# A change to a kernel

A Trainium2 kernel in Tile for eight cores. Each change is traced through the code before it is run; then its result is given, and at the end why.

## The inputs

From the reference program:

~~~python
kernel_name = 'mk_adj_resnorm_d2_adj_r2_7d6f2f'
~~~

The reference program's inputs, by name, type and shape, before any split over the cores:

~~~text
x: bfloat16 [2048, 512]
adj: bfloat16 [2048, 2048]
L0_gnn_W_seq: bfloat16 [512, 512]
L0_gnn_a1: bfloat16 [32]
L0_gnn_a2: bfloat16 [32]
L0_gnn_W_out: bfloat16 [512, 512]
L0_gnn_b_out: bfloat16 [512]
L1_gnn_W: bfloat16 [8, 512, 64]
L1_gnn_a1: bfloat16 [8, 64]
L1_gnn_a2: bfloat16 [8, 64]
L1_gnn_W1: bfloat16 [256, 512]
L1_gnn_b1: bfloat16 [256]
L1_gnn_W2: bfloat16 [128, 256]
L1_gnn_b2: bfloat16 [128]
L1_gnn_W3: bfloat16 [256, 128]
L1_gnn_b3: bfloat16 [256]
L1_gnn_W4: bfloat16 [512, 256]
L1_gnn_b4: bfloat16 [512]
~~~

## The kernel

This version passes the check below.

~~~python
import contextlib
import concourse.bass as bass
import concourse.tile as tile
from concourse import mybir
from concourse.masks import make_identity
from concourse.kernels.custom_comms.mesh import tile_mesh_alltoall_device
from concourse.kernels.custom_comms.subchip_allgather import get_dma_mask_from_physical
from concourse.libnrt import PhysicalAddress
from concourse.replica_groups import logical_to_physical_core_id
BF = mybir.dt.bfloat16
F32 = mybir.dt.float32
A = mybir.AluOpType
AF = mybir.ActivationFunctionType
COMPUTE = {
    mybir.EngineType.PE, mybir.EngineType.DVE, mybir.EngineType.Activation, mybir.EngineType.Pool,
}
GROUPS = [list(range(8))]
N = 2048
D = 512
NT = N // 128
CLAMP = 40.0
EPS = 1e-5
PLAN0 = (
    "D0 A2 D5 D1 D8 P0 xS0 M1 xS1 D3 E1 xS2 M5 xS3 M8 E5 A6 P2 E0 M3 E8 A10 D4 E3 M6 A12 "
    "D13 E6 P10 D9 E2 M13 A7 M12 E13 M9 A14 E12 P4 E10 M7 E9 A15 M14 E7 D16 E14 A20 D11 D17 P16 E4 "
    "M11 A23 M20 E11 M17 A21 E20 D19 P15 E17 E16 D25 A18 M21 M19 E21 A26 M18 E19 P23 E15 M25 E18 A29 M26 E25 "
    "D22 A24 E26 xV D28 P29 E23 M22 A27 xW M24 E22 M28 E24 xY A30 M27 E28 E29 D31 E27 M30 M31 E30 E31 "
)
PLAN1 = (
    "A1 D2 D6 M2 A0 P1 M6 E2 D11 A8 E6 D9 M11 A3 M8 E11 P0 E1 M9 A4 E8 D7 E9 D14 A5 D10 "
    "M4 P3 E0 A12 M14 E4 M5 E14 A13 M12 E5 P7 M10 E3 E12 M13 E10 D15 E13 M15 E7 E15 "
)
def input_shard_spec():
    return {"x": (("core_a", "core_b", "hbm"), None)}
def kernel(tc, ins, outs):
    nc = tc.nc
    out = outs[0]
    with (
        tc.sbuf_pool(name="const", bufs=1) as cp,
        tc.sbuf_pool(name="work", bufs=1) as wp,
        tc.sbuf_pool(name="ring", bufs=4) as rp,
        tc.psum_pool(name="acc", bufs=1) as ap_,
        tc.psum_pool(name="ps", bufs=4) as pp,
    ):
        ident = cp.tile([128, 128], BF, name="ident")
        x_sb = cp.tile([128, 2, D], BF, name="x_sb")
        w0 = cp.tile([128, 4, D], BF, name="w0")
        wo = cp.tile([128, 4, D], BF, name="wo")
        w1g = cp.tile([128, 4, 8, 64], BF, name="w1g")
        m1t = cp.tile([128, 4, 256], BF, name="m1t")
        m2t = cp.tile([128, 2, 128], BF, name="m2t")
        m3t = cp.tile([128, 1, 256], BF, name="m3t")
        m4t = cp.tile([128, 2, 512], BF, name="m4t")
        adjT = cp.tile([128, NT, N], BF, name="adjT")
        av1 = cp.tile([128, 2, 4], BF, name="av1")
        bo = cp.tile([1, D], BF, name="bo")
        b4 = cp.tile([1, D], BF, name="b4")
        b123 = cp.tile([128, 5], BF, name="b123")
        bias = cp.tile([128, 5], F32, name="bias")
        ones = cp.tile([1, 128], BF, name="ones")
        col1 = cp.tile([128, 1], BF, name="col1")
        wz = cp.tile([128, 512], BF, name="wz")
        nc.vector.memset(wz[:], 0.0)
        make_identity(nc, ident[:])
        nc.vector.memset(ones[:], 1.0)
        nc.vector.memset(col1[:], 1.0)
        def warm(n, after=None):
            src = wz[:] if after is None else after
            t = pp.tile([128, 512], F32, name="warm", tag="warm", bufs=1)
            for _ in range(n):
                nc.tensor.matmul(t[:], lhsT=wz[:, 0:128], rhs=src, start=True, stop=True, skip_group_check=True)
        warm(12)
        arow = cp.tile([1, 2, 32], BF, name="arow")
        for i, nm in enumerate(("L0_gnn_a1", "L0_gnn_a2")):
            nc.scalar.dma_start(arow[:, i, :], ins[nm][:].unsqueeze(0))
        nc.scalar.preload_act_table_set("natural_log_exp_and_others")
        def adj_load(j0, j1):
            nc.sync.dma_start_transpose(adjT[:, j0:j1, :], ins["adj"][:, j0 * 128 : j1 * 128])
        def late_loads():
            for kt in range(4):
                nc.sync.dma_start(
                    w1g[:, kt], ins["L1_gnn_W"][:, kt * 128 : kt * 128 + 128, :].rearrange("h p d -> p h d")
                )
            with nc.allow_non_contiguous_dma(reason="small vectors"):
                for i, nm in enumerate(("L1_gnn_a1", "L1_gnn_a2")):
                    nc.sync.dma_start(av1[:, i], ins[nm][:, :].flatten().rearrange("(q p) -> p q", p=128))
                nc.sync.dma_start(b123[:, 0:2], ins["L1_gnn_b1"][:].rearrange("(m p) -> p m", p=128))
                nc.sync.dma_start(b123[:, 2:3], ins["L1_gnn_b2"][:].unsqueeze(1))
                nc.sync.dma_start(b123[:, 3:5], ins["L1_gnn_b3"][:].rearrange("(m p) -> p m", p=128))
            nc.sync.dma_start(wo[:], ins["L0_gnn_W_out"][:, :].rearrange("(k p) f -> p k f", p=128))
            nc.sync.dma_start(bo[:], ins["L0_gnn_b_out"][:].unsqueeze(0))
            nc.sync.dma_start(b4[:], ins["L1_gnn_b4"][:].unsqueeze(0))
        ab0 = cp.tile([128, 4, 32], BF, name="ab0")
        ab1 = cp.tile([128, 4, 16], BF, name="ab1")
        sel = cp.tile([128, 2, 128], BF, name="sel")
        epsc = cp.tile([128, 1], F32, name="epsc")
        nc.vector.memset(sel[:], 0.0)
        for i in range(2):
            for g in range(4):
                o = (g // 2) * 4 + 2 * i + g % 2
                nc.vector.memset(sel[32 * g : 32 * g + 32, i, o : o + 121 : 40], 1.0)
        nc.vector.memset(ab1[:], 0.0)
        nc.vector.memset(epsc[:], EPS)
        f1 = ab1[:].rearrange("p a b -> p (a b)")
        def early_vectors(arow):
            arep = cp.tile([1, 2, 4, 32], BF, name="arep")
            nc.vector.tensor_copy(arep[:], arow[:].unsqueeze(2).to_broadcast([1, 2, 4, 32]))
            ac = pp.tile([128, 2], F32, name="ac", tag="ps")
            for i in range(2):
                nc.tensor.matmul(
                    ac[:, i : i + 1], lhsT=arep[:, i].rearrange("p a b -> p (a b)"), rhs=ones[:, 0:1],
                    start=True, stop=True,
                )
            acs = cp.tile([128, 2], F32, name="acs")
            nc.vector.tensor_copy(acs[:], ac[:])
            t0 = cp.tile([128, 128], BF, name="abt")
            nc.vector.tensor_scalar(t0[:], sel[:, 0, :], acs[:, 0:1], None, A.mult)
            nc.vector.scalar_tensor_tensor(
                ab0[:].rearrange("p a b -> p (a b)"), sel[:, 1, :], acs[:, 1:2], t0[:], A.mult, A.add
            )
        def late_vectors():
            nc.vector.tensor_copy(bias[:], b123[:])
            for i in range(2):
                for g in range(2):
                    o = 2 * g + i
                    nc.vector.tensor_copy(f1[64 * g : 64 * g + 64, o : o + 61 : 20], av1[64 * g : 64 * g + 64, i, :])
        def transpose_weight(w, name):
            wT = wp.tile([128, 4, D], BF, name=name + "T", tag="wT")
            for q in range(4):
                t = pp.tile([128, 4, 128], BF, name="tp", tag="ps")
                for kt in range(4):
                    nc.tensor.transpose(t[:, kt, :], w[:, kt, q * 128 : q * 128 + 128], ident[:])
                cpy = nc.vector.tensor_copy if q % 2 == 0 else nc.scalar.copy
                cpy(wT[:, q, :], t[:].rearrange("p a b -> p (a b)"))
            return wT
        def fold_sums(wT, ab, ncol):
            ps = pp.tile([128, 4, ncol], F32, name="fold", tag="ps")
            for kt in range(4):
                for q in range(4):
                    nc.tensor.matmul(
                        ps[:, kt, :], lhsT=wT[:, q, kt * 128 : kt * 128 + 128], rhs=ab[:, q, :],
                        start=(q == 0), stop=(q == 3),
                    )
            return ps
        def fold_copy(ps, ncol, name):
            wa = cp.tile([128, 4, ncol], BF, name=name + "A")
            nc.vector.tensor_copy(wa[:], ps[:])
            return wa
        def fold(wT, ab, ncol, name):
            return fold_copy(fold_sums(wT, ab, ncol), ncol, name)
        def transpose_rows(src, name, evac=None):
            dst = wp.tile([128, 4, 2, 128], BF, name=name, tag="tr", bufs=2)
            for rb in range(2):
                t = pp.tile([128, 4, 128], BF, name="tp", tag="ps")
                for k in range(4):
                    nc.tensor.transpose(t[:, k, :], src(rb, k), ident[:])
                if evac is not None:
                    evac(dst[:, :, rb, :], t[:])
                elif rb == 0:
                    nc.vector.tensor_copy(dst[:, :, rb, :], t[:])
                else:
                    nc.scalar.copy(dst[:, :, rb, :], t[:])
            return dst
        def project(xT, w, get_wa, nh, name):
            width = 32 + 2 * nh
            snd = wp.tile([128, 8, 2, width], F32, name=name + "snd", tag="snd")
            rcv = cp.tile([128, 8, 2, width], F32, name=name + "rcv")
            sb = snd[:].rearrange("p s b w -> p (s b w)").bitcast(BF).rearrange("p (s b w) -> p s b w", s=8, b=2)
            wa = None
            for rb in range(2):
                ps = pp.tile([128, D], F32, name="proj", tag="ps")
                for k in range(4):
                    nc.tensor.matmul(ps[:], lhsT=xT[:, k, rb, :], rhs=w[:, k, :], start=(k == 0), stop=(k == 3))
                v = ps[:].rearrange("p (s c) -> p s c", s=8)
                if rb == 0:
                    nc.vector.tensor_copy(sb[:, :, rb, 0:64], v)
                    wa = get_wa()
                else:
                    nc.scalar.copy(sb[:, :, rb, 0:64], v)
            ss = pp.tile([128, 2, 8, 2 * nh], F32, name="score", tag="ps")
            for rb in range(2):
                for k in range(4):
                    nc.tensor.matmul(ss[:, rb], lhsT=xT[:, k, rb, :], rhs=wa[:, k, :], start=(k == 0), stop=(k == 3))
            nc.vector.tensor_copy(snd[:, :, :, 32:].rearrange("p s b w -> p b s w"), ss[:])
            tile_mesh_alltoall_device(
                tc,
                rcv[:].rearrange("p r b w -> p r (b w)"),
                snd[:].rearrange("p r b w -> p r (b w)"),
                replica_groups=GROUPS,
            )
            return rcv, sb
        def out_of_range(s2, nh, name):
            mx = wp.tile([128, 2], F32, name=name + "mx")
            bad = wp.tile([128, 1], BF, name=name + "bad")
            cnt = wp.tile([1, 1], mybir.dt.int32, name=name + "cnt")
            s2v = s2.rearrange("p j h -> p h j")
            nc.vector.tensor_reduce(mx[:, 0:1], s2v, mybir.AxisListType.XY, A.max)
            nc.vector.tensor_reduce(mx[:, 1:2], s2v, mybir.AxisListType.XY, A.min)
            nc.vector.tensor_scalar(mx[:, 1:2], mx[:, 1:2], -1.0, mx[:, 0:1], A.mult, A.max)
            nc.vector.tensor_scalar(bad[:], mx[:, 0:1], mx[:, 1:2], CLAMP, A.max, A.is_gt)
            t = pp.tile([1, 1], F32, name="cnt", tag="ps")
            nc.tensor.matmul(t[:], lhsT=bad[:], rhs=col1[:], start=True, stop=True)
            nc.vector.tensor_copy(cnt[:], t[:])
            return nc.values_load(cnt[:], min_val=0, max_val=128)
        def attend_true_max(rcv, nh, dh, layer, hid, name):
            r32 = rcv[:].rearrange("p r b w -> p (r b) w")
            rbf = rcv[:].rearrange("p r b w -> p (r b w)").bitcast(BF).rearrange("p (j w) -> p j w", j=NT)
            s1 = r32[:, :, 32 : 32 + nh]
            s2 = r32[:, :, 32 + nh : 32 + 2 * nh]
            big = 65500.0 if layer == 0 else 9e15
            at = (lambda h: bass.ds(h, 1)) if nh > 1 else (lambda h: slice(0, 1))
            parts = [wp.tile([128, NT], BF, name=name + "sp%d" % i) for i in range(3)]
            rest = wp.tile([128, NT], F32, name=name + "rest")
            s1h = wp.tile([128, NT], F32, name=name + "s1h")
            seq = wp.tile([128, NT, dh], BF, name=name + "seq")
            with tc.For_i(0, nh, 1) if nh > 1 else contextlib.nullcontext(0) as h:
                nc.vector.tensor_copy(rest[:].unsqueeze(2), s2[:, :, at(h)])
                nc.vector.tensor_copy(s1h[:].unsqueeze(2), s1[:, :, at(h)])
                nc.vector.tensor_copy(
                    seq[:], rbf[:, :, bass.ds(h * dh, dh)] if nh > 1 else rbf[:, :, 0:dh]
                )
                for i in range(3):
                    nc.vector.tensor_copy(parts[i][:], rest[:])
                    if i < 2:
                        nc.vector.tensor_tensor(rest[:], rest[:], parts[i][:], A.subtract)
                S2 = [rp.tile([128, 1024], F32, name="S2" + name, tag="ep", bufs=3) for _ in range(2)]
                for c in range(4):
                    ub = pp.tile([128, 512], F32, name="ub", tag="ps")
                    for j in range(4):
                        for i in range(3):
                            nc.tensor.matmul(
                                ub[:, j * 128 : j * 128 + 128],
                                lhsT=parts[i][:, 4 * c + j : 4 * c + j + 1].to_broadcast([128, 128]),
                                rhs=ident[:], start=(i == 0), stop=(i == 2),
                            )
                    nc.vector.tensor_copy(S2[c // 2][:, c % 2 * 512 : c % 2 * 512 + 512], ub[:])
                with tc.For_i(0, NT, 1) as it:
                    an = rp.tile([128, N], BF, name="t" + name, tag="e", bufs=8)
                    nc.sync.dma_start(an[:], ins["adj"][bass.ds(it * 128, 128), :])
                    m = wp.tile([128, 7], F32, name="fm", tag="fm")
                    nc.vector.tensor_copy(m[:, 6:7], s1h[:, bass.ds(it, 1)])
                    es = []
                    for c in range(2):
                        e = rp.tile([128, 1024], F32, name="t" + name, tag="e", bufs=8)
                        f = rp.tile([128, 1024], F32, name="t" + name, tag="e", bufs=8)
                        ac = an[:, c * 1024 : c * 1024 + 1024]
                        nc.vector.tensor_scalar(f[:], S2[c][:], m[:, 6:7], None, A.add)
                        nc.vector.scalar_tensor_tensor(e[:], f[:], 0.2, f[:], A.mult, A.max)
                        if layer:
                            nc.vector.tensor_scalar(f[:], ac, 0.0, None, A.is_gt)
                            nc.vector.tensor_scalar(f[:], f[:], big, -big, A.mult, A.add)
                        else:
                            nc.vector.tensor_scalar(f[:], ac, big, -big, A.mult, A.add)
                        nc.vector.tensor_tensor(e[:], e[:], f[:], A.add)
                        nc.vector.tensor_reduce(m[:, c : c + 1], e[:], mybir.AxisListType.X, A.max)
                        es.append(e)
                    nc.vector.tensor_scalar(m[:, 0:1], m[:, 0:1], m[:, 1:2], -1.0, A.max, A.mult)
                    p = rp.tile([128, N], BF, name="e" + name, tag="e", bufs=8)
                    for c in range(2):
                        nc.scalar.activation(
                            p[:, c * 1024 : c * 1024 + 1024], es[c][:], AF.Exp, bias=m[:, 0:1], accum_out=m[:, 2 + c : 3 + c]
                        )
                    nc.vector.tensor_tensor(m[:, 4:5], m[:, 2:3], m[:, 3:4], A.add)
                    nc.vector.reciprocal(m[:, 5:6], m[:, 4:5])
                    pT = rp.tile([128, NT, 128], BF, name="e" + name, tag="ep", bufs=3)
                    for q in range(4):
                        t = pp.tile([128, 4, 128], BF, name="tp", tag="ps")
                        for k in range(4):
                            jt = 4 * q + k
                            nc.tensor.transpose(t[:, k, :], p[:, jt * 128 : jt * 128 + 128], ident[:])
                        nc.vector.tensor_copy(pT[:, 4 * q : 4 * q + 4, :], t[:])
                    o = pp.tile([128, dh], F32, name="fo", tag="ps")
                    for jt in range(NT):
                        nc.tensor.matmul(
                            o[:], lhsT=pT[:, jt, :], rhs=seq[:, jt, :], start=(jt == 0), stop=(jt == NT - 1)
                        )
                    nc.vector.tensor_scalar(hid[:, bass.ds(it, 1), at(h), :], o[:].unsqueeze(1).unsqueeze(1), m[:, 5:6], None, A.mult)
        def attend(rcv, nh, dh, plan, hid, hr, name, nwarm, hooks=None, closing=None):
            r32 = rcv[:].rearrange("p r b w -> p (r b) w")
            rbf = rcv[:].rearrange("p r b w -> p (r b w)").bitcast(BF).rearrange("p (j w) -> p j w", j=NT)
            s1 = r32[:, :, 32 : 32 + nh]
            s2 = r32[:, :, 32 + nh : 32 + 2 * nh]
            s12c = wp.tile([128, NT, 2 * nh], F32, name=name + "s12c")
            ucol = wp.tile([128, NT, nh], BF, name=name + "ucol")
            wcol = wp.tile([128, NT, nh], F32, name=name + "wcol")
            nwcol = wp.tile([128, NT, nh], F32, name=name + "nwcol")
            es2 = wp.tile([128, NT, nh], F32, name=name + "es2")
            el2 = wp.tile([128, NT, nh], F32, name=name + "el2")
            V = wp.tile([128, NT, nh, dh + 1], BF, name=name + "V", tag="V")
            L = wp.tile([128, NT, nh, dh + 1], BF, name=name + "L", tag="L")
            U = [wp.tile([128, N], BF, name=name + "U%d" % h, tag="U%d" % h) for h in range(nh)]
            s12 = r32[:, :, 32 : 32 + 2 * nh]
            nc.vector.tensor_scalar(s12c[:], s12, CLAMP, -CLAMP, A.min, A.max)
            s1c, s2c = s12c[:, :, 0:nh], s12c[:, :, nh : 2 * nh]
            nc.scalar.activation(ucol[:], s1c, AF.Exp, scale=0.8)
            nc.scalar.activation(wcol[:], s2c, AF.Exp, scale=-0.8)
            nc.vector.tensor_scalar(nwcol[:], wcol[:], -1.0, None, A.mult)
            nc.scalar.activation(es2[:], s2c, AF.Exp)
            nc.scalar.activation(el2[:], s2c, AF.Exp, scale=0.2)
            thirds = ((0, 8, nc.vector.tensor_copy), (8, 12, nc.scalar.copy), (12, 16, nc.vector.tensor_copy))
            halves = ((0, 8, nc.vector.tensor_copy), (8, 16, nc.scalar.copy))
            for h in range(nh):
                for j0, j1, cpy in halves if h else thirds:
                    ub = pp.tile([128, (j1 - j0) * 128], BF, name="ub", tag="ps")
                    for j in range(j0, j1):
                        nc.tensor.transpose(
                            ub[:, (j - j0) * 128 : (j - j0) * 128 + 128],
                            ucol[:, j, h : h + 1].to_broadcast([128, 128]), ident[:],
                        )
                    cpy(U[h][:, j0 * 128 : j1 * 128], ub[:])
            for dst, f in ((V, es2), (L, el2)):
                nc.gpsimd.tensor_tensor(
                    dst[:, :, :, 0:dh], rbf[:, :, 0:64].rearrange("p j (h d) -> p j h d", h=nh),
                    f[:].unsqueeze(3).to_broadcast([128, NT, nh, dh]), A.mult,
                )
                nc.gpsimd.tensor_copy(dst[:, :, :, dh : dh + 1], f[:].unsqueeze(3))
            far = out_of_range(s2, nh, name)
            acc = ap_.tile([128, 3, 512], F32, name="acc", tag="acc")
            cell = nh * (dh + 1)
            per = 7 if nh == 2 else 6
            started = set()
            def accumulate(lhs, rhs, h, last):
                for ib in range(NT):
                    b, c = divmod(ib, per)
                    o = c * cell + h * (dh + 1)
                    nc.tensor.matmul(
                        acc[:, b, o : o + dh + 1], lhsT=lhs[:, ib * 128 : ib * 128 + 128], rhs=rhs,
                        start=b not in started, stop=last, skip_group_check=True,
                    )
                    started.add(b)
            tokens = plan.split()
            units = {}
            pool_last = [int(t[1:]) for t in tokens if t[0] == "P"][-1]
            with tc.manual_schedule(engines=COMPUTE):
                for pos, token in enumerate(tokens):
                    if token[0] == "x":
                        hooks[token]()
                        continue
                    op, k = token[0], int(token[1:])
                    jt, h = divmod(k, nh)
                    if op in "AD":
                        tag, bufs = ("ep", 3) if "P%d" % k in tokens else ("e", 8)
                        e = units[k] = rp.tile([128, N], BF, name=tag + name, tag=tag, bufs=bufs)
                        if op == "A":
                            nc.scalar.activation(e[:], U[h][:], AF.Relu, bias=nwcol[:, jt, h : h + 1])
                        else:
                            nc.vector.tensor_scalar(e[:], U[h][:], wcol[:, jt, h : h + 1], None, A.max)
                    elif op in "MP":
                        eng = nc.gpsimd if op == "P" else nc.vector
                        eng.tensor_tensor(units[k][:], units[k][:], adjT[:, jt, :], A.mult)
                        if k == pool_last:
                            nc.gpsimd.memset(hr[:, 0, 0, 0:1], 0.0)
                    else:
                        if "A%d" % k in tokens:
                            accumulate(adjT[:, jt, :], L[:, jt, h, :], h, False)
                        accumulate(units[k], V[:, jt, h, :], h, pos == len(tokens) - 1)
                if closing is not None:
                    closing()
                warm(nwarm, units[int(tokens[-1][1:])][:, 0:512])
                vs, recs = [], []
                for b in range(3):
                    n = min(per, NT - per * b)
                    v = acc[:, b, 0 : n * cell].rearrange("p (i h d) -> p i h d", i=n, h=nh)
                    rec = wp.tile([128, per, nh, 1], F32, name=name + "rec%d" % b)
                    nc.vector.reciprocal(rec[:, :n], v[:, :, :, dh : dh + 1])
                    vs.append((v, n))
                    recs.append(rec)
                for b in range(2):
                    v, n = vs[b]
                    nc.vector.tensor_tensor(
                        hid[:, per * b : per * b + n], v[:, :, :, 0:dh], recs[b][:, :n].to_broadcast([128, n, nh, dh]), A.mult
                    )
                v, n = vs[2]
                for i in range(n):
                    for h in range(nh):
                        nc.scalar.activation(
                            hid[:, 2 * per + i, h, :], v[:, i, h, 0:dh], AF.Copy, scale=recs[2][:, i, h, :]
                        )
            with tc.If(far > 0, preferred_fallthrough_block=False):
                attend_true_max(rcv, nh, dh, 0 if nh == 2 else 1, hid, name)
        def to_rows(hid, hr, name, evac=None):
            tile_mesh_alltoall_device(
                tc, hr[:], hid[:].rearrange("p (s b) h d -> p s b (h d)", b=2), "R P S b c -> S P b R c",
                replica_groups=GROUPS,
            )
            return transpose_rows(
                lambda rb, k: hr[:, rb, 2 * k : 2 * k + 2, :].rearrange("p a b -> p (a b)"), name + "hT", evac
            )
        def moments(r):
            st = wp.tile([128, 6], F32, name="bnst", tag="bnst", bufs=2)
            mv = wp.tile([128, 2], F32, name="bnmv", tag="bnmv", bufs=2)
            nc.vector.bn_stats(st[:], r)
            nc.vector.bn_aggr(mv[:], st[:])
            return mv
        def inv_std(mv):
            ln = wp.tile([128, 1], F32, name="bnln", tag="bnln", bufs=2)
            rs = wp.tile([128, 1], F32, name="bnrs", tag="bnrs", bufs=2)
            nc.scalar.activation(ln[:], mv[:, 1:2], AF.Ln, bias=epsc[:])
            nc.scalar.activation(rs[:], ln[:], AF.Exp, scale=-0.5)
            return rs
        def layernorm(r, dst):
            mv = moments(r)
            rs = inv_std(mv)
            nc.vector.tensor_scalar(dst, r, mv[:, 0:1], rs[:], A.subtract, A.mult)
        with tc.manual_schedule(engines={mybir.EngineType.SP}):
            nc.sync.dma_start(w0[:], ins["L0_gnn_W_seq"][:, :].rearrange("(k p) f -> p k f", p=128))
            nc.sync.dma_start(x_sb[:], ins["x"][:, :].rearrange("(b p) f -> p b f", p=128))
            adj_load(0, 1)
            adj_load(1, 2)
            w0T = transpose_weight(w0[:], "w0")
            xT = transpose_rows(lambda rb, k: x_sb[:, rb, k * 128 : k * 128 + 128], "xT")
            early_vectors(arow)
            rcv0, snd0 = project(xT, w0[:], lambda: fold(w0T, ab0, 32, "w0"), 2, "l0")
            stage = adjT[:, NT - 2 : NT, :].rearrange("p j (i c) -> p (j i c)", c=256).rearrange("p (i c) -> p i c", c=256)
            nc.sync.dma_start(stage, ins["adj"][:, 256:512].rearrange("(i p) c -> p i c", p=128))
            for j in range(4, 12, 2):
                adj_load(j, j + 2)
            nc.sync.dma_start_transpose(m1t[:], ins["L1_gnn_W1"][:, :])
            nc.sync.dma_start_transpose(m2t[:], ins["L1_gnn_W2"][:, :])
            nc.sync.dma_start_transpose(m3t[:], ins["L1_gnn_W3"][:, :])
            nc.sync.dma_start_transpose(m4t[:], ins["L1_gnn_W4"][:, :])
            adj_load(12, 14)
        warm(4, snd0[:, :, 0, 0:64])
        w1v = w1g[:].rearrange("p k h d -> p k (h d)")
        def stage_transpose(q):
            jt, c = divmod(q, 2)
            t = late_ps["s%d" % q] = pp.tile([128, 1024], BF, name="tp", tag="ps")
            for i in range(8):
                nc.tensor.transpose(
                    t[:, i * 128 : i * 128 + 128], stage[:, 8 * c + i, jt * 128 : jt * 128 + 128], ident[:]
                )
        def stage_copy(q):
            jt, c = divmod(q, 2)
            if q == 0:
                stage_transpose(0)
                stage_transpose(1)
            elif q == 2:
                stage_transpose(2)
                stage_transpose(3)
            nc.scalar.copy(adjT[:, 2 + jt, c * 1024 : c * 1024 + 1024], late_ps["s%d" % q][:])
            if q == 3:
                with tc.manual_schedule(engines={mybir.EngineType.SP}):
                    adj_load(NT - 2, NT)
                    late_loads()
        w1T = wp.tile([128, 4, D], BF, name="w1T", tag="wT")
        late_ps = {}
        def late_transpose(q):
            t = late_ps[q] = pp.tile([128, 4, 128], BF, name="tp", tag="ps")
            for kt in range(4):
                nc.tensor.transpose(t[:, kt, :], w1v[:, kt, q * 128 : q * 128 + 128], ident[:])
        def late_copy(q):
            nc.scalar.copy(w1T[:, q, :], late_ps[q][:].rearrange("p a b -> p (a b)"))
        def weight_mean():
            t = late_ps["m"] = pp.tile([128, D], F32, name="wm", tag="ps")
            for k in range(4):
                nc.tensor.matmul(t[:], lhsT=mean512[:], rhs=w1v[:, k, :], start=(k == 0), stop=(k == 3))
        def weight_mean_copy():
            nc.scalar.copy(wmean[:], late_ps["m"][:])
        def closing0():
            for q in range(4):
                late_transpose(q)
            for q in range(4):
                late_copy(q)
            for rb in range(2):
                nc.scalar.activation(
                    xc[:, rb, :], x_sb[:, rb, :], AF.Identity, bias=shift1[:], scale=-1.0 / D, accum_out=xmean[:, rb : rb + 1]
                )
            for rb in range(2):
                nc.scalar.activation(xc[:, rb, :], x_sb[:, rb, :], AF.Identity, bias=xmean[:, rb : rb + 1])
            ps = fold_sums(w1T, ab1, 16)
            nc.scalar.copy(wa[:], ps[:])
            nc.scalar.copy(waf[:], ps[:])
        wa = cp.tile([128, 4, 16], BF, name="wa")
        waf = cp.tile([128, 4, 16], F32, name="waf")
        mean512 = cp.tile([128, 128], BF, name="mean512")
        nc.gpsimd.memset(mean512[:], 1.0 / D)
        shift1 = cp.tile([128, 1], F32, name="shift1")
        nc.gpsimd.memset(shift1[:], -1.0 / D)
        wmean = cp.tile([128, D], F32, name="wmean")
        xmean = cp.tile([128, 2], F32, name="xmean")
        xc = cp.tile([128, 2, D], F32, name="xc")
        hooks0 = {"xV": late_vectors, "xW": weight_mean, "xY": weight_mean_copy}
        for q in range(4):
            hooks0["xS%d" % q] = lambda q=q: stage_copy(q)
        hr = [cp.tile([128, 2, 8, 64], BF, name="hr%d" % i) for i in range(2)]
        hb0 = wp.tile([128, NT, 2, 32], BF, name="hb0")
        attend(rcv0, 2, 32, PLAN0, hb0, hr[0], "l0", 14, hooks0, closing0)
        x1 = wp.tile([128, 2, D], F32, name="x1")
        x1b = wp.tile([128, 2, D], BF, name="x1b")
        x1lo = wp.tile([128, 2, D], BF, name="x1lo")
        w1c = cp.tile([128, 4, D], BF, name="w1c")
        def fill(n):
            t = pp.tile([128, 512], F32, name="warm", tag="warm", bufs=1)
            for _ in range(n):
                nc.tensor.matmul(t[:, 0:128], lhsT=wz[:, 0:128], rhs=wz[:, 0:128], start=True, stop=True, skip_group_check=True)
        with tc.manual_schedule(engines={mybir.EngineType.PE, mybir.EngineType.DVE, mybir.EngineType.Activation}):
            wam = pp.tile([128, 16], F32, name="wam", tag="ps")
            for k in range(4):
                nc.tensor.matmul(wam[:], lhsT=mean512[:], rhs=wa[:, k, :], start=(k == 0), stop=(k == 3))
            wams = cp.tile([128, 16], F32, name="wams")
            nc.vector.tensor_copy(wams[:], wam[:])
            wac = cp.tile([128, 4, 16], BF, name="wac")
            nc.vector.tensor_tensor(wac[:], waf[:], wams[:].unsqueeze(1).to_broadcast([128, 4, 16]), A.subtract)
            ys = []
            for rb in range(2):
                y = pp.tile([128, D], F32, name="y", tag="ps")
                nc.tensor.matmul(y[:], lhsT=ones[:], rhs=bo[:], start=True, stop=False)
                ys.append(y)
            hT = to_rows(hb0, hr[0], "l0")
            nc.gpsimd.tensor_tensor(w1c[:], w1v, wmean[:].unsqueeze(1).to_broadcast([128, 4, D]), A.subtract)
            for rb in range(2):
                for k in range(4):
                    nc.tensor.matmul(ys[rb][:], lhsT=hT[:, k, rb, :], rhs=wo[:, k, :], start=False, stop=(k == 3))
            exs = [wp.tile([128, D], F32, name="ex%d" % rb) for rb in range(2)]
            zs = [wp.tile([128, D], BF, name="z%d" % rb) for rb in range(2)]
            for rb in range(2):
                nc.scalar.activation(exs[rb][:], ys[rb][:], AF.Exp)
                nc.vector.scalar_tensor_tensor(xc[:, rb, :], ys[rb][:], 0.0, xc[:, rb, :], A.max, A.add)
                nc.vector.scalar_tensor_tensor(zs[rb][:], exs[rb][:], 1.0, xc[:, rb, :], A.min, A.add)
            zT = wp.tile([128, 4, 2, 128], BF, name="zT", tag="tr", bufs=2)
            for rb in range(2):
                fill(10)
                t = pp.tile([128, 4, 128], BF, name="tp", tag="ps")
                for k in range(4):
                    nc.tensor.transpose(t[:, k, :], zs[rb][:, k * 128 : k * 128 + 128], ident[:])
                nc.scalar.copy(zT[:, :, rb, :], t[:])
            mv = [moments(zs[rb][:]) for rb in range(2)]
            rs = [inv_std(mv[rb]) for rb in range(2)]
            snd1 = wp.tile([128, 8, 2, 34], F32, name="l1snd", tag="snd")
            rcv1 = cp.tile([128, 8, 2, 34], F32, name="l1rcv")
            sb = snd1[:].rearrange("p s b w -> p (s b w)").bitcast(BF).rearrange("p (s b w) -> p s b w", s=8, b=2)
            ss = pp.tile([128, 2, 8, 2], F32, name="score", tag="ps")
            pr = []
            for rb in range(2):
                ps = pp.tile([128, D], F32, name="proj", tag="ps")
                for k in range(4):
                    nc.tensor.matmul(ps[:], lhsT=zT[:, k, rb, :], rhs=w1c[:, k, :], start=(k == 0), stop=(k == 3))
                for k in range(4):
                    nc.tensor.matmul(ss[:, rb], lhsT=zT[:, k, rb, :], rhs=wac[:, k, :], start=(k == 0), stop=(k == 3))
                pr.append(ps[:].rearrange("p (s c) -> p s c", s=8))
            nc.vector.tensor_scalar(sb[:, :, 0, 0:64], pr[0], rs[0][:], None, A.mult)
            nc.scalar.activation(sb[:, 0:4, 1, 0:64], pr[1][:, 0:4], AF.Copy, scale=rs[1][:])
            nc.vector.tensor_scalar(sb[:, 4:8, 1, 0:64], pr[1][:, 4:8], rs[1][:], None, A.mult)
            for rb in range(2):
                nc.vector.tensor_scalar(snd1[:, :, rb, 32:], ss[:, rb], rs[rb][:], None, A.mult)
            for rb in range(2):
                nc.gpsimd.tensor_scalar(x1[:, rb, :], zs[rb][:], mv[rb][:, 0:1], rs[rb][:], A.subtract, A.mult)
            tile_mesh_alltoall_device(
                tc, rcv1[:].rearrange("p r b w -> p r (b w)"), snd1[:].rearrange("p r b w -> p r (b w)"),
                replica_groups=GROUPS,
            )
            for rb in range(2):
                nc.scalar.copy(x1b[:, rb, :], x1[:, rb, :])
                nc.vector.tensor_tensor(x1lo[:, rb, :], x1[:, rb, :], x1b[:, rb, :], A.subtract)
        warm(10, sb[:, :, 0, 0:64])
        hid1 = wp.tile([128, NT, 1, 64], BF, name="hid1")
        attend(rcv1, 1, 64, PLAN1, hid1, hr[1], "l1", 10)
        def elu_evac(dst, src):
            e = wp.tile([128, 512], F32, name="eh", tag="eh", bufs=2)
            e = e[:].rearrange("p (a b) -> p a b", a=4)
            nc.scalar.activation(e, src, AF.Exp)
            nc.vector.tensor_scalar(e, e, -1.0, 0.0, A.add, A.min)
            nc.vector.tensor_tensor(dst, src, e, A.max)
        o1 = wp.tile([128, 2, 2, 128], BF, name="o1")
        o2 = wp.tile([128, 1, 2, 128], BF, name="o2")
        o3 = wp.tile([128, 2, 2, 128], BF, name="o3")
        yo = wp.tile([128, 2, D], BF, name="yo")
        with tc.manual_schedule(engines={mybir.EngineType.PE, mybir.EngineType.DVE, mybir.EngineType.Activation}):
            ym = [pp.tile([128, D], F32, name="y2", tag="ps") for _ in range(2)]
            for rb in range(2):
                nc.tensor.matmul(ym[rb][:], lhsT=ones[:], rhs=b4[:], start=True, stop=False)
                nc.tensor.matmul(ym[rb][:], lhsT=ident[:], rhs=x1b[:, rb, :], start=False, stop=False)
            for rb in range(2):
                nc.tensor.matmul(ym[rb][:], lhsT=ident[:], rhs=x1lo[:, rb, :], start=False, stop=False)
            eT = to_rows(hid1, hr[1], "l1", elu_evac)
            mlp = ap_.tile([128, 3, 512], F32, name="mlp", tag="acc")
            def dense(nk, nm, wT, src, rb, bank, at):
                for m in range(nm):
                    for k in range(nk):
                        nc.tensor.matmul(
                            mlp[:, bank, at + 128 * m : at + 128 * m + 128], lhsT=wT[:, k, m * 128 : m * 128 + 128],
                            rhs=src[:, k, rb, :], start=(k == 0), stop=(k == nk - 1), skip_group_check=True,
                        )
            def relu(dst, rb, m, bank, at, bcol, on_act):
                ps = mlp[:, bank, at + 128 * m : at + 128 * m + 128]
                bcol += m
                if on_act:
                    nc.scalar.activation(dst[:, m, rb, :], ps, AF.Relu, bias=bias[:, bcol : bcol + 1])
                else:
                    nc.vector.tensor_scalar(dst[:, m, rb, :], ps, bias[:, bcol : bcol + 1], 0.0, A.add, A.max)
            def close(rb):
                for k in range(2):
                    nc.tensor.matmul(ym[rb][:], lhsT=o3[:, k, rb, :], rhs=m4t[:, k, :], start=False, stop=(k == 1))
            def apply(rb, mv, rs):
                for c in range(2):
                    v = slice(c * 256, c * 256 + 256)
                    nc.vector.tensor_scalar(yo[:, rb, v], ym[rb][:, v], mv[:, 0:1], rs[:], A.subtract, A.mult)
            fill(20)
            dense(4, 2, m1t, eT, 0, 0, 0)
            relu(o1, 0, 0, 0, 0, 0, True)
            relu(o1, 0, 1, 0, 0, 0, False)
            fill(6)
            dense(2, 1, m2t, o1, 0, 0, 256)
            relu(o2, 0, 0, 0, 256, 2, False)
            dense(4, 2, m1t, eT, 1, 1, 0)
            relu(o1, 1, 0, 1, 0, 0, True)
            dense(1, 2, m3t, o2, 0, 2, 0)
            relu(o3, 0, 0, 2, 0, 3, True)
            relu(o3, 0, 1, 2, 0, 3, False)
            relu(o1, 1, 1, 1, 0, 0, False)
            fill(6)
            close(0)
            dense(2, 1, m2t, o1, 1, 1, 256)
            relu(o2, 1, 0, 1, 256, 2, True)
            mv0 = moments(ym[0][:])
            dense(1, 2, m3t, o2, 1, 2, 256)
            relu(o3, 1, 0, 2, 256, 3, True)
            rs0 = inv_std(mv0)
            relu(o3, 1, 1, 2, 256, 3, False)
            close(1)
            apply(0, mv0, rs0)
            mv1 = moments(ym[1][:])
            rs1 = inv_std(mv1)
            apply(1, mv1, rs1)
        H = D // 2
        every = adjT[:, 0:4, :].rearrange("p j (r c f) -> p (j r c) f", r=2, c=4).rearrange("p (c r) f -> p c r f", c=4)
        yv = yo[:].rearrange("p b (c f) -> p (b c) f", c=2)
        with tc.collective(replica_groups=GROUPS, sems=4, shared_outs=[every]) as cc:
            for arm in tc.SwitchCoreId([mybir.EngineType.Pool], n=256):
                rank = arm.logical % 8
                phys = [
                    logical_to_physical_core_id(arm.logical - rank + r, arm.node_id_4 & 1, trn_type="TRN2")
                    for r in range(8)
                ]
                root = PhysicalAddress.from_phys(phys[0])
                masks = [get_dma_mask_from_physical(p, phys[0]) for p in phys]
                for c in range(4 if rank else 0):
                    cc.remote_dma(
                        every[:, c, rank], yv[:, c, :], remote_sem=cc.sems[c], pid=root.pnc, routing_id=root.rid,
                        dma_engine_mask=masks[rank],
                    )
                if rank == 0:
                    cc.wait_entry_barrier(synchronizes=[every])
                    for c in range(4):
                        cc.wait_inc(cc.sems[c], sum(m.bit_count() for m in masks[1:]), acquire=[every[:, c]])
        ov = out[:, :].rearrange("(r b p) (c f) -> b c p r f", b=2, p=128, c=2)
        for c in range(4):
            if c % 2 == 0:
                nc.sync.dma_start(out[c * 64 : c * 64 + 128, :], yo[:, c // 2, :])
            nc.sync.dma_start(ov[c // 2, c % 2][:, 1:8, :], every[:, c, 1:8, :])
~~~

## The check

Each version is built for the chip and then run in the instruction-level simulator with its race detector on. The run must end, and the outputs must be finite and agree with the reference within bounds. A version can fail by a data race, a semaphore race, a deadlock, NaN or inf, wrong values, a read of memory that it has not written, or a refusal by the build. The simulator fills memory that was never written with NaN and refuses most reads of bytes that still belong to an earlier tile. Tile gives a tile its slot at its first write; tiles of one tag take their slots in the order in which the code first writes them, while other ready work may be reordered; a deadlock over slots is found when the kernel is built. The race detector takes semaphore waits and drains, with what follows from them, as order. Queue order serves between TensorE's matmuls and transposes, except in the row-tile case below; on another engine it does not order a compute instruction's write after an earlier compute instruction's read, whatever the distance. It also counts as data races, when nothing orders them, two engines on one PSUM bank and 32-partition quadrant, reads included; two matmuls from different row tiles of one tiling mode into one bank and quadrant; and two Pool instructions in which different Q7 cores both read or both write the same 16 partitions, the cores being counted from each operand's start partition. A wait on an engine's compute instruction covers its earlier compute instructions. Most reads of SBUF or PSUM bytes last written under another tensor's name are refused, padding included.

## Change 1, to the kernel above

~~~diff
--- before.py
+++ after.py
@@ -21,10 +21,10 @@
 CLAMP = 40.0
 EPS = 1e-5
 PLAN0 = (
-    "D0 A2 D5 D1 D8 P0 xS0 M1 xS1 D3 E1 xS2 M5 xS3 M8 E5 A6 P2 E0 M3 E8 A10 D4 E3 M6 A12 "
-    "D13 E6 P10 D9 E2 M13 A7 M12 E13 M9 A14 E12 P4 E10 M7 E9 A15 M14 E7 D16 E14 A20 D11 D17 P16 E4 "
-    "M11 A23 M20 E11 M17 A21 E20 D19 P15 E17 E16 D25 A18 M21 M19 E21 A26 M18 E19 P23 E15 M25 E18 A29 M26 E25 "
-    "D22 A24 E26 xV D28 P29 E23 M22 A27 xW M24 E22 M28 E24 xY A30 M27 E28 E29 D31 E27 M30 M31 E30 E31 "
+    "D0 xU M0 A2 D1 E0 D3 xS0 P2 M1 xS1 D6 E1 xS2 D12 xS3 D11 D8 A9 M6 P3 E2 M11 E6 A5 M9 "
+    "E11 A4 M8 E9 P12 E3 M5 E8 A14 D13 E5 D16 M13 A15 P4 M14 E12 E13 A7 M16 E14 D18 E16 A10 M7 P15 "
+    "M18 E4 A17 E7 M10 E18 D19 A22 E10 M17 P19 E15 D28 A21 M22 E17 D31 E22 A24 D30 D27 P21 D29 E19 A23 M24 "
+    "M28 E24 A20 M23 E28 P30 A26 M31 E21 xW M20 A25 E23 M26 E20 M27 E31 xY E26 M25 E30 E27 M29 E25 xV E29 "
 )
 PLAN1 = (
     "A1 D2 D6 M2 A0 P1 M6 E2 D11 A8 E6 D9 M11 A3 M8 E11 P0 E1 M9 A4 E8 D7 E9 D14 A5 D10 "
@@ -275,7 +275,7 @@
                             o[:], lhsT=pT[:, jt, :], rhs=seq[:, jt, :], start=(jt == 0), stop=(jt == NT - 1)
                         )
                     nc.vector.tensor_scalar(hid[:, bass.ds(it, 1), at(h), :], o[:].unsqueeze(1).unsqueeze(1), m[:, 5:6], None, A.mult)
-        def attend(rcv, nh, dh, plan, hid, hr, name, nwarm, hooks=None, closing=None):
+        def attend(rcv, nh, dh, plan, hid, hr, name, nwarm, pool_after, hooks=None, closing=None):
             r32 = rcv[:].rearrange("p r b w -> p (r b) w")
             rbf = rcv[:].rearrange("p r b w -> p (r b w)").bitcast(BF).rearrange("p (j w) -> p j w", j=NT)
             s1 = r32[:, :, 32 : 32 + nh]
@@ -297,10 +297,8 @@
             nc.vector.tensor_scalar(nwcol[:], wcol[:], -1.0, None, A.mult)
             nc.scalar.activation(es2[:], s2c, AF.Exp)
             nc.scalar.activation(el2[:], s2c, AF.Exp, scale=0.2)
-            thirds = ((0, 8, nc.vector.tensor_copy), (8, 12, nc.scalar.copy), (12, 16, nc.vector.tensor_copy))
-            halves = ((0, 8, nc.vector.tensor_copy), (8, 16, nc.scalar.copy))
-            for h in range(nh):
-                for j0, j1, cpy in halves if h else thirds:
+            def build_u(h, parts):
+                for j0, j1, cpy in parts:
                     ub = pp.tile([128, (j1 - j0) * 128], BF, name="ub", tag="ps")
                     for j in range(j0, j1):
                         nc.tensor.transpose(
@@ -308,6 +306,7 @@
                             ucol[:, j, h : h + 1].to_broadcast([128, 128]), ident[:],
                         )
                     cpy(U[h][:, j0 * 128 : j1 * 128], ub[:])
+            build_u(0, ((0, 8, nc.vector.tensor_copy), (8, 12, nc.scalar.copy), (12, 16, nc.vector.tensor_copy)))
             for dst, f in ((V, es2), (L, el2)):
                 nc.gpsimd.tensor_tensor(
                     dst[:, :, :, 0:dh], rbf[:, :, 0:64].rearrange("p j (h d) -> p j h d", h=nh),
@@ -333,6 +332,9 @@
             pool_last = [int(t[1:]) for t in tokens if t[0] == "P"][-1]
             with tc.manual_schedule(engines=COMPUTE):
                 for pos, token in enumerate(tokens):
+                    if token == "xU":
+                        build_u(1, ((0, 8, nc.vector.tensor_copy), (8, 16, nc.scalar.copy)))
+                        continue
                     if token[0] == "x":
                         hooks[token]()
                         continue
@@ -350,12 +352,13 @@
                         eng.tensor_tensor(units[k][:], units[k][:], adjT[:, jt, :], A.mult)
                         if k == pool_last:
                             nc.gpsimd.memset(hr[:, 0, 0, 0:1], 0.0)
+                            pool_after()
                     else:
                         if "A%d" % k in tokens:
                             accumulate(adjT[:, jt, :], L[:, jt, h, :], h, False)
                         accumulate(units[k], V[:, jt, h, :], h, pos == len(tokens) - 1)
                 if closing is not None:
-                    closing()
+                    closing[0]()
                 warm(nwarm, units[int(tokens[-1][1:])][:, 0:512])
                 vs, recs = [], []
                 for b in range(3):
@@ -376,6 +379,8 @@
                         nc.scalar.activation(
                             hid[:, 2 * per + i, h, :], v[:, i, h, 0:dh], AF.Copy, scale=recs[2][:, i, h, :]
                         )
+                if closing is not None:
+                    closing[1]()
             with tc.If(far > 0, preferred_fallthrough_block=False):
                 attend_true_max(rcv, nh, dh, 0 if nh == 2 else 1, hid, name)
         def to_rows(hid, hr, name, evac=None):
@@ -432,11 +437,8 @@
         def stage_copy(q):
             jt, c = divmod(q, 2)
             if q == 0:
-                stage_transpose(0)
-                stage_transpose(1)
-            elif q == 2:
-                stage_transpose(2)
-                stage_transpose(3)
+                for i in range(4):
+                    stage_transpose(i)
             nc.scalar.copy(adjT[:, 2 + jt, c * 1024 : c * 1024 + 1024], late_ps["s%d" % q][:])
             if q == 3:
                 with tc.manual_schedule(engines={mybir.EngineType.SP}):
@@ -456,39 +458,36 @@
                 nc.tensor.matmul(t[:], lhsT=mean512[:], rhs=w1v[:, k, :], start=(k == 0), stop=(k == 3))
         def weight_mean_copy():
             nc.scalar.copy(wmean[:], late_ps["m"][:])
-        def closing0():
+        def center_weights():
+            nc.gpsimd.tensor_tensor(w1c[:], w1v, wmean[:].unsqueeze(1).to_broadcast([128, 4, D]), A.subtract)
+        def weight_transposes():
             for q in range(4):
                 late_transpose(q)
+        def weight_fold():
             for q in range(4):
                 late_copy(q)
-            for rb in range(2):
-                nc.scalar.activation(
-                    xc[:, rb, :], x_sb[:, rb, :], AF.Identity, bias=shift1[:], scale=-1.0 / D, accum_out=xmean[:, rb : rb + 1]
-                )
-            for rb in range(2):
-                nc.scalar.activation(xc[:, rb, :], x_sb[:, rb, :], AF.Identity, bias=xmean[:, rb : rb + 1])
             ps = fold_sums(w1T, ab1, 16)
             nc.scalar.copy(wa[:], ps[:])
             nc.scalar.copy(waf[:], ps[:])
         wa = cp.tile([128, 4, 16], BF, name="wa")
         waf = cp.tile([128, 4, 16], F32, name="waf")
+        one_row = cp.tile([1, D], BF, name="one_row")
+        nc.gpsimd.memset(one_row[:], 1.0)
+        minus1 = cp.tile([128, 1], F32, name="minus1")
+        nc.gpsimd.memset(minus1[:], -1.0)
         mean512 = cp.tile([128, 128], BF, name="mean512")
         nc.gpsimd.memset(mean512[:], 1.0 / D)
-        shift1 = cp.tile([128, 1], F32, name="shift1")
-        nc.gpsimd.memset(shift1[:], -1.0 / D)
         wmean = cp.tile([128, D], F32, name="wmean")
-        xmean = cp.tile([128, 2], F32, name="xmean")
-        xc = cp.tile([128, 2, D], F32, name="xc")
+        w1c = cp.tile([128, 4, D], BF, name="w1c")
         hooks0 = {"xV": late_vectors, "xW": weight_mean, "xY": weight_mean_copy}
         for q in range(4):
             hooks0["xS%d" % q] = lambda q=q: stage_copy(q)
         hr = [cp.tile([128, 2, 8, 64], BF, name="hr%d" % i) for i in range(2)]
         hb0 = wp.tile([128, NT, 2, 32], BF, name="hb0")
-        attend(rcv0, 2, 32, PLAN0, hb0, hr[0], "l0", 14, hooks0, closing0)
+        attend(rcv0, 2, 32, PLAN0, hb0, hr[0], "l0", 14, center_weights, hooks0, (weight_transposes, weight_fold))
         x1 = wp.tile([128, 2, D], F32, name="x1")
         x1b = wp.tile([128, 2, D], BF, name="x1b")
         x1lo = wp.tile([128, 2, D], BF, name="x1lo")
-        w1c = cp.tile([128, 4, D], BF, name="w1c")
         def fill(n):
             t = pp.tile([128, 512], F32, name="warm", tag="warm", bufs=1)
             for _ in range(n):
@@ -505,56 +504,71 @@
             for rb in range(2):
                 y = pp.tile([128, D], F32, name="y", tag="ps")
                 nc.tensor.matmul(y[:], lhsT=ones[:], rhs=bo[:], start=True, stop=False)
+                nc.tensor.matmul(y[:], lhsT=ones[:], rhs=one_row[:], start=False, stop=False)
                 ys.append(y)
+            lnp = ap_.tile([128, 3, 512], F32, name="lnp", tag="acc")
+            scores = lnp[:, 2, 0:32].rearrange("p (b s c) -> p b s c", b=2, s=8)
+            begun = []
+            def layer1_sums(src, rb, first):
+                for k in range(4):
+                    nc.tensor.matmul(
+                        lnp[:, rb, :], lhsT=src[:, k, rb, :], rhs=w1c[:, k, :], start=first and k == 0,
+                        stop=not first and k == 3, skip_group_check=True,
+                    )
+                for k in range(4):
+                    nc.tensor.matmul(
+                        lnp[:, 2, rb * 16 : rb * 16 + 16], lhsT=src[:, k, rb, :], rhs=wac[:, k, :], start=not begun,
+                        stop=not first and k == 3, skip_group_check=True,
+                    )
+                    begun.append(k)
+            layer1_sums(xT, 0, True)
             hT = to_rows(hb0, hr[0], "l0")
-            nc.gpsimd.tensor_tensor(w1c[:], w1v, wmean[:].unsqueeze(1).to_broadcast([128, 4, D]), A.subtract)
             for rb in range(2):
                 for k in range(4):
                     nc.tensor.matmul(ys[rb][:], lhsT=hT[:, k, rb, :], rhs=wo[:, k, :], start=False, stop=(k == 3))
+            layer1_sums(xT, 1, True)
             exs = [wp.tile([128, D], F32, name="ex%d" % rb) for rb in range(2)]
-            zs = [wp.tile([128, D], BF, name="z%d" % rb) for rb in range(2)]
-            for rb in range(2):
-                nc.scalar.activation(exs[rb][:], ys[rb][:], AF.Exp)
-                nc.vector.scalar_tensor_tensor(xc[:, rb, :], ys[rb][:], 0.0, xc[:, rb, :], A.max, A.add)
-                nc.vector.scalar_tensor_tensor(zs[rb][:], exs[rb][:], 1.0, xc[:, rb, :], A.min, A.add)
-            zT = wp.tile([128, 4, 2, 128], BF, name="zT", tag="tr", bufs=2)
-            for rb in range(2):
-                fill(10)
+            els = [wp.tile([128, D], BF, name="el%d" % rb) for rb in range(2)]
+            zs = [wp.tile([128, D], F32, name="z%d" % rb) for rb in range(2)]
+            elT = wp.tile([128, 4, 2, 128], BF, name="elT", tag="tr", bufs=2)
+            mv = []
+            for rb in range(2):
+                nc.scalar.activation(exs[rb][:], ys[rb][:], AF.Exp, bias=minus1[:])
+                nc.vector.scalar_tensor_tensor(els[rb][:], exs[rb][:], 1.0, ys[rb][:], A.min, A.max)
+                if rb:
+                    mv.append(moments(zs[0][:]))
+                nc.vector.tensor_tensor(zs[rb][:], els[rb][:], x_sb[:, rb, :], A.add)
+            mv.append(moments(zs[1][:]))
+            rs = []
+            for rb in range(2):
                 t = pp.tile([128, 4, 128], BF, name="tp", tag="ps")
                 for k in range(4):
-                    nc.tensor.transpose(t[:, k, :], zs[rb][:, k * 128 : k * 128 + 128], ident[:])
-                nc.scalar.copy(zT[:, :, rb, :], t[:])
-            mv = [moments(zs[rb][:]) for rb in range(2)]
-            rs = [inv_std(mv[rb]) for rb in range(2)]
+                    nc.tensor.transpose(t[:, k, :], els[rb][:, k * 128 : k * 128 + 128], ident[:])
+                nc.scalar.copy(elT[:, :, rb, :], t[:])
+            for rb in range(2):
+                rs.append(inv_std(mv[rb]))
+                layer1_sums(elT, rb, False)
             snd1 = wp.tile([128, 8, 2, 34], F32, name="l1snd", tag="snd")
             rcv1 = cp.tile([128, 8, 2, 34], F32, name="l1rcv")
             sb = snd1[:].rearrange("p s b w -> p (s b w)").bitcast(BF).rearrange("p (s b w) -> p s b w", s=8, b=2)
-            ss = pp.tile([128, 2, 8, 2], F32, name="score", tag="ps")
-            pr = []
-            for rb in range(2):
-                ps = pp.tile([128, D], F32, name="proj", tag="ps")
-                for k in range(4):
-                    nc.tensor.matmul(ps[:], lhsT=zT[:, k, rb, :], rhs=w1c[:, k, :], start=(k == 0), stop=(k == 3))
-                for k in range(4):
-                    nc.tensor.matmul(ss[:, rb], lhsT=zT[:, k, rb, :], rhs=wac[:, k, :], start=(k == 0), stop=(k == 3))
-                pr.append(ps[:].rearrange("p (s c) -> p s c", s=8))
+            pr = [lnp[:, rb, :].rearrange("p (s c) -> p s c", s=8) for rb in range(2)]
             nc.vector.tensor_scalar(sb[:, :, 0, 0:64], pr[0], rs[0][:], None, A.mult)
-            nc.scalar.activation(sb[:, 0:4, 1, 0:64], pr[1][:, 0:4], AF.Copy, scale=rs[1][:])
-            nc.vector.tensor_scalar(sb[:, 4:8, 1, 0:64], pr[1][:, 4:8], rs[1][:], None, A.mult)
-            for rb in range(2):
-                nc.vector.tensor_scalar(snd1[:, :, rb, 32:], ss[:, rb], rs[rb][:], None, A.mult)
-            for rb in range(2):
-                nc.gpsimd.tensor_scalar(x1[:, rb, :], zs[rb][:], mv[rb][:, 0:1], rs[rb][:], A.subtract, A.mult)
+            nc.scalar.activation(sb[:, :, 1, 0:64], pr[1], AF.Copy, scale=rs[1][:])
+            for rb in range(2):
+                nc.vector.tensor_scalar(snd1[:, :, rb, 32:], scores[:, rb], rs[rb][:], None, A.mult)
             tile_mesh_alltoall_device(
                 tc, rcv1[:].rearrange("p r b w -> p r (b w)"), snd1[:].rearrange("p r b w -> p r (b w)"),
                 replica_groups=GROUPS,
             )
             for rb in range(2):
+                nc.vector.tensor_scalar(x1[:, rb, :], zs[rb][:], mv[rb][:, 0:1], rs[rb][:], A.subtract, A.mult)
                 nc.scalar.copy(x1b[:, rb, :], x1[:, rb, :])
-                nc.vector.tensor_tensor(x1lo[:, rb, :], x1[:, rb, :], x1b[:, rb, :], A.subtract)
+        def x1_rest():
+            for rb in range(2):
+                nc.gpsimd.tensor_tensor(x1lo[:, rb, :], x1[:, rb, :], x1b[:, rb, :], A.subtract)
         warm(10, sb[:, :, 0, 0:64])
         hid1 = wp.tile([128, NT, 1, 64], BF, name="hid1")
-        attend(rcv1, 1, 64, PLAN1, hid1, hr[1], "l1", 10)
+        attend(rcv1, 1, 64, PLAN1, hid1, hr[1], "l1", 10, x1_rest)
         def elu_evac(dst, src):
             e = wp.tile([128, 512], F32, name="eh", tag="eh", bufs=2)
             e = e[:].rearrange("p (a b) -> p a b", a=4)
~~~

### Trace

1. Hunks in order.
 - PLAN0 is replaced, with a new token `xU`; PLAN1 is unchanged.
 - `attend` gains `pool_after`. The U build becomes `build_u`, with head 0 built early and head 1 at `xU` (tag "ps").
 - `pool_after()` runs after the memset at `k == pool_last`. `closing` becomes a pair.
 - `stage_copy(0)` issues all four stage transposes ("ps", four slots).
 - `center_weights` moves the gpsimd subtraction producing `w1c` into the plan. `xc`, `xmean` and `shift1` go; `one_row` and `minus1` come.
 - The middle block gets `lnp` (tag "acc", three banks), `layer1_sums`, `els`, `elT` and F32 `zs`. x1 moves to VectorE, and `x1lo` goes to gpsimd in `x1_rest`.

2. PLAN0 and `xU`. Start of plan: `D0 xU M0 A2 D1`. D0 reads U[0], which `build_u(0, ...)` filled over columns 0..2047. `xU` writes U[1] over j 0..8 and 8..16, and D1 (h = 1) comes after it. A2 is jt 1, h 0. No odd k stands ahead of `xU`. Layer 1 has nh = 1 and no `xU`, so `build_u(1)` is never called there. The head-1 build is written before it is read.

3. Stage transposes. Can four tiles at once deadlock tag "ps"? Each is [128, 1024] BF, 2048 bytes, one bank; bufs is 4. Between xS0 and xS3 the tokens are `P2 M1 xS1 D6 E1 xS2 D12 xS3`; E1 writes `acc`, not "ps". Earlier holders are the `ub` tiles and `cnt`, each with a reader already issued. ScalarE copies s0..s3 in order and frees all four. No cycle. `M6` (adjT 3) follows xS3, and jt 14/15 (k from 28) follow `adj_load(NT - 2, NT)`.

4. Closing pair. `closing[0]` is `weight_transposes`: four "ps" tiles. Then come `warm` (its own tag) and the normalisation, then `closing[1]` copies them and allocates `fold`. Nothing between asks for a "ps" slot, so for its slot `fold` waits only on late_copy(0).

5. Pool hook in layer 0. Which token fires it? The P tokens of PLAN0 in order are P2, P3, P12, P4, P15, P19, P21, P30, so `pool_last` is 30. No M30 exists; the hook fires once, at P30. It runs `nc.gpsimd.tensor_tensor(w1c[:], w1v, wmean[:]..., A.subtract)`.

6. Who writes `wmean` by then? Its only writer is `nc.scalar.copy(wmean[:], late_ps["m"][:])` in `weight_mean_copy`, token `xY`. The last plan line reads `M28 E24 A20 M23 E28 P30 A26 M31 E21 xW M20 A25 E23 M26 E20 M27 E31 xY`. P30 is the sixth token of that line, `xW` (the matmul) the tenth, and `xY` comes seven tokens after `xW`. The Python loop calls the hook at P30, so the subtraction is traced before both the matmul and the copy.

7. Could ordering rescue it? Dependencies are built from accesses in traced order, so the later copy becomes a write after this read; it cannot become its producer. `wmean` comes from `cp` under its own name with bufs=1, and no memset touches it. At the read it has no first write, hence not even a slot by that rule. The operand w1v is loaded by `late_loads` at xS3 and is fine; `wmean` is not. In the earlier code the subtraction stood after `to_rows`, behind xY, and that order is now gone. This is a read of unwritten bytes on every schedule.

8. Layer 1 hook. PLAN1's last P is P7; `x1_rest` reads `x1` and `x1b`, both written after the all-to-all call and before `attend`. `x1lo` is read by the later `ym` matmuls. Sound.

9. `lnp` shares tag "acc". Acc's last readers are the normalisation of layer 0, before it; `mlp` and the layer-1 acc follow in turn. Bank 0 has start on its first matmul only, and so does bank 1. Bank 2 has start only while `begun` is empty: rb 0 writes columns 0..15, rb 1 columns 16..31. The Trainium skill's PSUM page says a matmul without the first flag overwrites where the bit is clear, so rb 1 lands clean and elT adds afterwards.

10. Arithmetic. ys holds y+1. Exp with bias -1 gives exp(y), and max(min(exp y, 1), y+1) is elu+1. The constant one is removed by the mean, and the centred w1c and wac annihilate it. Correct, given a correct w1c.

11. Tag "tr", bufs 2: xT, l0hT, elT, and later l1hT. elT's first write needs the slot of xT or l0hT; the last reads of both, up to `layer1_sums(xT, 1, True)`, are issued before it. No cycle. "ps" in this block: wam frees, two y tiles, two tp tiles from hT, then elT's tp tiles. That fits four.

12. SBUF space, bytes per partition, padded to 32. Const pool 107424 (adjT 65536 included), ring 45056, work 59680 (zs 4096, els 2048, exs 4096 included). The sum is 212160 against about 212,800 (about 208 KiB). It fits by about 650, unless helpers such as `make_identity` take more; their lines are not printed.

13. Engines. The gpsimd operands of `w1c` and `x1lo` are all SBUF. `scalar_tensor_tensor` into els takes one PSUM input. `one_row` and `minus1` are written by gpsimd memsets before use.

14. Weighing. The certain fault is the read of `wmean` at P30, ahead of its only write at xY; it needs no particular schedule. The tight space total is the only possible earlier refusal, and the printed tiles fit. The forecast is that the version fails on the read of never-written `wmean`, as a refused read or as NaN fill entering w1c.

Verdict before the run: it reads memory that it has not written, or goes out of bounds (chance of passing: 3 in 100).

### Result

The version read memory that it had not written, or went out of bounds.

~~~text
concourse.bass_interp.WorkerFailure: Worker process crashed during simulation: 1 (exit code 1), 2 (exit code 1), 3 (exit code 1), 4 (exit code 1), 5 (exit code 1), 6 (exit code 1), 7 (exit code 1), 8 (exit code 1)
Worker 1 raised RuntimeError: Attempt to read data for sbuf tensor wmean_295 (id: 43) accessed memory that's uninitialized
(The other workers' errors are in this exception's `raised`, and on stderr.)
~~~

## Trying a fix

Steps 5 to 7 already found this fault: `wmean_295`, uninitialized in worker 1, is the operand `center_weights` reads at P30, before its sole writer at `xY`. A repair can trace `xW` and `xY` ahead of P30; moving those two tokens keeps the Pool hook inside the plan.

~~~diff
--- before.py
+++ after.py
@@ -25,5 +25,5 @@
     "E11 A4 M8 E9 P12 E3 M5 E8 A14 D13 E5 D16 M13 A15 P4 M14 E12 E13 A7 M16 E14 D18 E16 A10 M7 P15 "
     "M18 E4 A17 E7 M10 E18 D19 A22 E10 M17 P19 E15 D28 A21 M22 E17 D31 E22 A24 D30 D27 P21 D29 E19 A23 M24 "
-    "M28 E24 A20 M23 E28 P30 A26 M31 E21 xW M20 A25 E23 M26 E20 M27 E31 xY E26 M25 E30 E27 M29 E25 xV E29 "
+    "M28 E24 A20 xW M23 E28 xY P30 A26 M31 E21 M20 A25 E23 M26 E20 M27 E31 E26 M25 E30 E27 M29 E25 xV E29 "
 )
 PLAN1 = (
~~~

The mean matmul and its ScalarE copy now precede the Pool subtraction, so `wmean` is written and the read waits for it. `w1g` is loaded from xS3 on, and that load depends on no later token. The mean takes one "ps" slot, free by then; ring slots are unchanged, at most three "ep" and eight "e". The build already reached simulation, so space fits. What remains is a fault hidden later, in `lnp` or in the numerical bounds. Chance of passing: 82 in 100.

The patched version passed the check.

The run confirms that the build and the simulation accept `wmean` with `xW` and `xY` traced ahead of P30; the patched version was not run on a chip. The patch cures the fault and adds no wait beyond the needed one. It keeps the whole change, but TensorE and ScalarE now meet the mean's matmuls and copy earlier in their fixed order. Calling `center_weights` at the end of `weight_mean_copy`, in place of the call at P30, is another place to mend (not run).

## Why change 1 failed

A dependency runs only from an access traced earlier, so a copy traced later becomes a write after the read and never its source. That order comes from the code; the check's rule on unwritten memory makes it a refusal. Before the change the subtraction stood after `to_rows`, past the whole plan and so past `xY`.

A chip would be harmed too (not run): Pool would subtract whatever those SBUF bytes held.

The trace in hindsight. The forecast was right, and steps 5 to 7 decided it. One step is false in a number. Step 6 says "`xY` comes seven tokens after `xW`"; xW is token 10 of that line and xY token 18, so it comes eight after, with seven between. The finding stands. The byte totals of step 12 recount to 107424, 45056 and 59680, sum 212160, leaving about 650. That step rested on unprinted helper lines; the result settles its doubt, since the build finished and simulation began. The patched version, which moves two tokens and adds no tile, supports the checks of `xU`, the stage transposes, `lnp` and the tag "tr". No second fault showed.

To carry over. When an operation is moved into a schedule string and hung on a token such as the last P, find the token or other code that writes each of its operands and confirm that it comes earlier in the emitted order. A hook keyed to one kind of token can move when the plan is rewritten.
